# Phase 2 placement of the transpose and z product on the tensor engine, placement of the c2 split, and batched statistics at the tail

A Trainium2 kernel in raw Bass, reviewed for correctness before it was run.

## The reference

~~~python
import numpy as np
import jax
import jax.numpy as jnp
def _softmax(x, axis=-1):
    return jax.nn.softmax(x, axis=axis)
def _gelu(x):
    return jax.nn.gelu(x, approximate=True)
def _silu(x):
    return jax.nn.silu(x)
def _sigmoid(x):
    return jax.nn.sigmoid(x)
def _layernorm(x, axis=-1, eps=1e-05):
    m = jnp.mean(x, axis=axis, keepdims=True)
    v = jnp.var(x, axis=axis, keepdims=True)
    return (x - m) / jnp.sqrt(v + eps)
def _scatter_add(tgt, idx, src, axis=0):
    return tgt.at[idx].add(src)
def _segment_sum(src, seg, n):
    return jax.ops.segment_sum(src, seg, n)
kernel_name = 'mk_seq_postln_d1_jaxref_r8_44db34'
def setup_inputs(seed: int=0):
    np.random.seed(seed)
    _w = jnp.asarray
    def _L0_attn_setup():
        import jax, jax.numpy as jnp
        import numpy as np
        B, T, H, S, F, G = (2, 256, 512, 128, 1248, 6)
        GRAD_ORDER_MIN = 4
        THD = 2.5
        key = jax.random.key(seed)
        ks = jax.random.split(key, 9)
        sc = 0.02
        hidden_states = jax.random.normal(ks[0], (B, T, H), jnp.float32)
        up_w = jax.random.normal(ks[1], (S, H), jnp.float32) * sc
        gate_w = jax.random.normal(ks[2], (S, H), jnp.float32) / np.sqrt(H)
        local_point = jax.random.normal(ks[3], (S,), jnp.float32)
        local_approx_output = jax.random.normal(ks[4], (H, S), jnp.float32) * sc
        fuse_weight = jax.random.normal(ks[5], (H, S, G), jnp.float32) * sc
        discount_factor = jnp.asarray(np.cumsum(np.log(np.arange(1, G + 1, dtype=np.float64))), jnp.float32)
        ffn_gate_w = jax.random.normal(ks[6], (F, H), jnp.float32) * sc
        ffn_up_w = jax.random.normal(ks[7], (F, H), jnp.float32) * sc
        ffn_down_w = jax.random.normal(ks[8], (H, F), jnp.float32) * sc
        return {'hidden_states': hidden_states, 'up_w': up_w, 'gate_w': gate_w, 'local_point': local_point, 'local_approx_output': local_approx_output, 'fuse_weight': fuse_weight, 'discount_factor': discount_factor, 'ffn_gate_w': ffn_gate_w, 'ffn_up_w': ffn_up_w, 'ffn_down_w': ffn_down_w}
    _L0_attn_in = _L0_attn_setup()
    def _L0_ffn_setup():
        import jax, jax.numpy as jnp
        import numpy as np
        DIM = 512
        INTER = 1792
        SPARSITY = 32
        RANK = 16
        key = jax.random.key(seed)
        ks = jax.random.split(key, 5)
        B, T = (32, 1)
        x = jax.random.normal(ks[0], (B, T, DIM), dtype=jnp.float32)
        c1_w = jax.random.normal(ks[1], (RANK, DIM), dtype=jnp.float32) * (1.0 / np.sqrt(DIM))
        c2_w = jax.random.normal(ks[2], (INTER, RANK), dtype=jnp.float32) * (1.0 / np.sqrt(RANK))
        w1 = jax.random.normal(ks[3], (INTER, DIM), dtype=jnp.float32) * (1.0 / np.sqrt(DIM))
        w2t = jax.random.normal(ks[4], (INTER, DIM), dtype=jnp.float32) * (1.0 / np.sqrt(INTER))
        return {'x': x, 'c1_w': c1_w, 'c2_w': c2_w, 'w1': w1, 'w2t': w2t}
    _L0_ffn_in = _L0_ffn_setup()
    _d = {'L0_attn_hidden_states': _L0_attn_in['hidden_states'], 'L0_attn_up_w': _L0_attn_in['up_w'], 'L0_attn_gate_w': _L0_attn_in['gate_w'], 'L0_attn_local_point': _L0_attn_in['local_point'], 'L0_attn_local_approx_output': _L0_attn_in['local_approx_output'], 'L0_attn_fuse_weight': _L0_attn_in['fuse_weight'], 'L0_attn_discount_factor': _L0_attn_in['discount_factor'], 'L0_attn_ffn_gate_w': _L0_attn_in['ffn_gate_w'], 'L0_attn_ffn_up_w': _L0_attn_in['ffn_up_w'], 'L0_attn_ffn_down_w': _L0_attn_in['ffn_down_w'], 'L0_ffn_c1_w': _L0_ffn_in['c1_w'], 'L0_ffn_c2_w': _L0_ffn_in['c2_w'], 'L0_ffn_w1': _L0_ffn_in['w1'], 'L0_ffn_w2t': _L0_ffn_in['w2t']}
    _x0 = _d['L0_attn_hidden_states']
    _d['L0_attn_hidden_states'] = jax.random.normal(jax.random.fold_in(jax.random.key(seed), 1), (2, 1024, 512), dtype=_x0.dtype)
    del _x0
    return _d
def reference(L0_attn_hidden_states, L0_attn_up_w, L0_attn_gate_w, L0_attn_local_point, L0_attn_local_approx_output, L0_attn_fuse_weight, L0_attn_discount_factor, L0_attn_ffn_gate_w, L0_attn_ffn_up_w, L0_attn_ffn_down_w, L0_ffn_c1_w, L0_ffn_c2_w, L0_ffn_w1, L0_ffn_w2t):
    def _L0_attn_ref(hidden_states, up_w, gate_w, local_point, local_approx_output, fuse_weight, discount_factor, ffn_gate_w, ffn_up_w, ffn_down_w):
        import jax, jax.numpy as jnp
        import numpy as np
        B, T, H, S, F, G = (2, 256, 512, 128, 1248, 6)
        GRAD_ORDER_MIN = 4
        THD = 2.5
        approx_up = hidden_states @ up_w.T
        gate_pre = hidden_states @ gate_w.T
        delta = gate_pre - local_point
        neg_factor = jnp.where(delta > 0, 1.0, -1.0).astype(hidden_states.dtype)
        delta_abs = jnp.abs(delta)
        log_delta = jnp.log(delta_abs)
        keep = (delta_abs <= THD).astype(hidden_states.dtype)
        approx_out = approx_up @ local_approx_output.T
        for idx in range(G):
            m = idx + 1
            dterm = jnp.exp(log_delta * m - discount_factor[idx])
            if m % 2 == 1:
                dterm = dterm * neg_factor
            tmp = dterm * approx_up
            if m > GRAD_ORDER_MIN:
                tmp = tmp * keep
            approx_out = approx_out + tmp @ fuse_weight[:, :, idx].T
        ffn_out = jax.nn.silu(hidden_states @ ffn_gate_w.T) * (hidden_states @ ffn_up_w.T) @ ffn_down_w.T
        return approx_out + ffn_out
    def _L0_ffn_ref(x, c1_w, c2_w, w1, w2t):
        import jax, jax.numpy as jnp
        import numpy as np
        DIM = 512
        INTER = 1792
        SPARSITY = 32
        RANK = 16
        B, T, M = x.shape
        xf = x.reshape(B * T, M)
        inter = xf @ c1_w.T @ c2_w.T
        n_blocks = INTER // SPARSITY
        blk = inter.reshape(B * T, n_blocks, SPARSITY)
        idx = jnp.argmax(blk, axis=-1) + jnp.arange(0, INTER, SPARSITY)
        w1_g = w1[idx]
        w2_g = w2t[idx]
        h = jax.nn.relu(jnp.einsum('bkm,bm->bk', w1_g, xf))
        out = jnp.einsum('bk,bkm->bm', h, w2_g)
        return out.reshape(B, T, M)
    x = L0_attn_hidden_states
    x = _layernorm(x + _L0_attn_ref(x, L0_attn_up_w, L0_attn_gate_w, L0_attn_local_point, L0_attn_local_approx_output, L0_attn_fuse_weight, L0_attn_discount_factor, L0_attn_ffn_gate_w, L0_attn_ffn_up_w, L0_attn_ffn_down_w), axis=-1)
    x = _layernorm(x + _L0_ffn_ref(x, L0_ffn_c1_w, L0_ffn_c2_w, L0_ffn_w1, L0_ffn_w2t), axis=-1)
    return x
_drawn_inputs = setup_inputs
def setup_inputs(seed=0):
    import zlib
    import numpy as np
    out = dict(_drawn_inputs(seed))
    spreads = {}
    factors = {}
    for name, (base, spread) in spreads.items():
        noise = np.random.default_rng([zlib.crc32(name.encode()), seed]).standard_normal(out[name].shape)
        drawn = base * np.exp(spread * noise) if base else spread * noise
        out[name] = jnp.asarray(drawn.astype(out[name].dtype))
    for name, factor in factors.items():
        out[name] = (out[name] * factor).astype(out[name].dtype)
    return out
~~~

## The kernel before

This version passed the check below.

Parts that the change does not touch are left out, as marked.

~~~python
from contextlib import ExitStack, contextmanager
import concourse.bass as bass
from concourse import mybir
F32 = mybir.dt.float32
F16 = mybir.dt.float16
BF16 = mybir.dt.bfloat16
I32 = mybir.dt.int32
U8 = mybir.dt.uint8
ALU = mybir.AluOpType
ACT = mybir.ActivationFunctionType
AX = mybir.AxisListType
ABSMAX = bass.bass_isa.ReduceOp.absmax
P = 128
TOKENS, H, S, G = 2048, 512, 128, 6
F1, F2, RANK, SPARSITY = 1248, 1792, 16, 32
THD, EPS = 2.5, 1e-5
KC = H // P
GT = 512
GROUPS = TOKENS // GT
TPG = GT // P
C1 = -(-F1 // P)
C2 = F2 // P
U1, U2 = C1 // 2, C2 // 2
BLOCKS = F2 // SPARSITY
COPIES = P // RANK
PICK_COLS = 448
PICKS = F2 // PICK_COLS
PB = PICK_COLS // SPARSITY
BPC = P // SPARSITY
W2_SLOT, W1_SLOT = 2 * H, 3 * H
W2_AT = 0
AUX_AT = W2_AT + C2 * W2_SLOT
AUX_WORDS = 2048
W1_AT = AUX_AT + AUX_WORDS
BIG_WORDS = W1_AT + C1 * W1_SLOT
XT_AT = W2_AT
FUSE_AT = XT_AT + 2 * KC * GT
UG_AT = FUSE_AT + (G + 1) * H
TERM_AT = UG_AT + KC * 2 * S
DELTA_AT = TERM_AT + (G + 1) * GT
assert DELTA_AT + 3 * GT <= AUX_AT
TOP = 13
X1_SCALE = 2.0 ** 9
HID_SCALE = 2.0 ** -17
CONST_COLS = 6 + SPARSITY + P
MAX_ORDER = [("x", 0), ("c1", 0), ("x", 1), ("w", 0), ("x", 2), ("w", 1), ("x", 3), ("w", 2)]
LOWER = 2.0 ** 34
# ... lines 48 to 63 left out
def program(nc, x, x_t, ug_t, point, discount, fuse_t, w1_all, c1_rep, c2_rep, w2_all, consts, out):
    ctx = ExitStack()
    with ctx:
        def sb(name, shape, dt):
            return ctx.enter_context(nc.sbuf_tensor(name, shape, dt))
        def sem(name):
            return ctx.enter_context(nc.semaphore(name))
# ... lines 71 to 95 left out
        c1_part, c1_all, c1_exp, c1_scale, c1_inv = [sc[:, i:i + 1] for i in range(59, 64)]
        stats = small[:, 0:24].rearrange("p (t s) -> p t s", t=TPG)
        mv = small[:, 24:32].rearrange("p (t s) -> p t s", t=TPG)
        ve, y, ya = small[:, 32:36], small[:, 36:40], small[:, 40:44]
        def words(at, n):
            return big32[:, at:at + n]
        xt = [words(XT_AT + i * KC * GT, KC * GT) for i in range(2)]
        fuse = [words(FUSE_AT + m * H, H) for m in range(G + 1)]
# ... lines 104 to 108 left out
        def w1_part(s, k, part):
            at = 2 * W1_AT + k * 2 * H + part * H
            return lambda a, n: big16[:, bass.ds(s * (2 * W1_SLOT) + (at + a), n)]
        def w2_part(c, k, part):
            at = 2 * W2_AT + k * 2 * H + part * H
            return lambda a, n: big16[:, bass.ds(c * (2 * W2_SLOT) + (at + a), n)]
        def x_part16(g, part, kc, a=0, n=GT):
            return xs[:, bass.ds(g * (2 * KC * GT) + ((part * KC + kc) * GT + a), n)]
        act32 = [work32[:, j * GT:(j + 1) * GT] for j in range(2)]
        def act_part(pair, j, part, a=0, n=GT):
            return work[:, bass.ds((pair % 2) * (4 * GT) + (4 * GT + (2 * j + part) * GT + a), n)]
        c2_raw = work32[:, 0:F2]
        c2_round = work[:, 2 * F2:3 * F2].bitcast(BF16)
# ... lines 122 to 137 left out
        def bank(name):
            return ctx.enter_context(nc.psum_tensor(name, [P, 512], F32))
        pa, pb, pick_a, pick_b = bank("pa"), bank("pb"), bank("pick_a"), bank("pick_b")
        acc = [bank(f"acc{t}") for t in range(TPG)]
        pick_bank = [pick_a, pick_b]
        fuse_in = [sem(f"fuse_in{i}") for i in range(3)]
        vectors_in, small_in, c2_in = sem("vectors_in"), sem("small_in"), sem("c2_in")
# ... lines 145 to 159 left out
        vstep = sem("vstep")
        delta_ready, terms_ready, banks_added = sem("delta_ready"), sem("terms_ready"), sem("banks_added")
        max_part, x_scaled, w_scaled, xlo_ready = sem("max_part"), sem("x_scaled"), sem("w_scaled"), sem("xlo_ready")
        w1_lo, w2_lo, swiglu_ready = sem("w1_lo"), sem("w2_lo"), sem("swiglu_ready")
# ... lines 164 to 168 left out
        N1 = GROUPS * C1
        def added(phase, g, t):
            return TPG * (1 + GROUPS * phase) + TPG * g + (t + 1)
        act_passed, vector_passed, tensor_passed = sem("act_passed"), sem("vector_passed"), sem("tensor_passed")
        def apart(engine, passed):
            engine.sem_inc(passed, 1)
        block = ctx.enter_context(nc.Block())
# ... lines 176 to 220 left out
        def _(pe):
            def split_product(dst, weights, g, stop=True):
                apart(pe, tensor_passed)
                for kc in range(KC):
                    for wp, xp in ((0, 0), (0, 1), (1, 0)):
                        mm = nc.tensor.matmul(dst[:, :], weights(wp)(kc * P, P), x_part16(g, xp, kc),
                                              start=(kc == 0 and wp == xp), stop=(stop and kc == KC - 1 and wp == 1))
                return mm
            def second_product(pair, j, weights, first, last, done=None, free=None):
                for t in range(TPG):
                    if free is not None:
                        pe.wait_ge(banks_added, free(t))
                    if t == 0 or free is not None:
                        apart(pe, tensor_passed)
                    for ap, wp in ((0, 0), (0, 1), (1, 0)):
                        mm = nc.tensor.matmul(acc[t][:, :], act_part(pair, j, ap, t * P, P), weights(wp)(0, H),
# ... lines 237 to 240 left out
            def phase0(g, i):
# ... lines 242 to 248 left out
                for m in range(G + 1):
                    if m == 0:
                        pe.wait_ge(u_copied, g + 1)
                        pe.wait_ge(fuse_in[0], 16)
                        pe.wait_ge(banks_added, g * TPG + TPG)
                    else:
                        pe.wait_ge(terms_ready, g * G + m)
# ... lines 256 to 286 left out
            def unit1(g, u, tile=None, start=False):
                for j in range(2):
                    n = g * C1 + u * 2 + j
                    s = (C1 - 1 - j) - u * 2
                    if not (start and j == 0):
                        pe.wait_ge(silu_ready, n)
                    split_product(pa, lambda part: w1_part(s, 0, part), g).then_inc(gate_ready, 1)
                    if tile is not None:
                        if j == 1:
                            pe.wait_ge(score_used, tile * PICKS + (PICKS + 1))
                        scores(tile, 2 * j, pick_a)
                    if not (start and j == 0):
                        pe.wait_ge(swiglu_ready, n)
                    split_product(pb, lambda part: w1_part(s, 1, part), g).then_inc(up_ready, 1)
                    if tile is not None:
                        if j == 1:
                            pe.wait_ge(score_used, tile * PICKS + (PICKS + 2))
                        scores(tile, 2 * j + 1, pick_b)
            def down(g, u, kind, tile=None):
                before = g * U1 + u - 1
                for j in range(2):
# ... lines 308 to 310 left out
                    first, last = kind == "first" and j == 0, kind == "last" and j == 1
                    second_product(before, j, lambda part: w1_part(slot, 2, part), first, last,
                                   done=down_ready if last else None,
                                   free=(lambda t: added(1, g - 1, t)) if first else None)
                    if tile is not None:
                        if j == 0:
                            transposes(tile, pick_a, tile * PICKS + 3)
                        else:
                            z_product(tile, g - 1, u - 1, pick_b, tile * PICKS + 4)
            pe.wait_ge(xlo_ready, GROUPS)
            pe.wait_ge(c1_lo, 1)
# ... lines 322 to 327 left out
            def group1(g, picks):
                t = (lambda u: (g - 1) * TPG + (u - 1)) if picks else (lambda u: None)
                unit1(g, 1)
                down(g, 1, "first", t(1))
                with pe.Fori(2, U1) as u:
                    unit1(g, u, t(u - 1))
                    down(g, u, "middle", t(u))
            group1(0, False)
            unit1(1, 0)
# ... lines 337 to 342 left out
            def second2(g, u, kind, after_first):
                before = g * U2 + u - 1
                for j in range(2):
                    c = (u - 1) * 2 + j if kind != "last" else C2 - 2 + j
                    pe.wait_ge(act_lo, N1 + before * 2 + j + 1)
                    first, last = kind == "first" and j == 0, kind == "last" and j == 1
                    second_product(before + GROUPS * U1, j, lambda part: w2_part(c, 1, part), first, last,
                                   done=sparse_ready if last else None,
                                   free=(lambda t: added(2, g - 1, t)) if first else None)
                    if j == 0:
                        after_first()
            def hidden(dst, c, g, unit, j):
                apart(pe, tensor_passed)
                split_product(dst, lambda part: w2_part(c, 0, part), g, stop=False)
                if j == 0:
                    pe.wait_ge(mask_ready, unit + 1)
                for t in range(TPG):
                    mm = nc.tensor.matmul(dst[:, t * P:(t + 1) * P], mask[:, (t * 2 + j) * P:(t * 2 + j + 1) * P],
                                          lower16, start=False, stop=(t == TPG - 1))
                mm.then_inc(hid_ready, 1)
            def unit2(g, u, after_first, after_hidden, after_third, kind, start=False, by_tile=False):
                for j, dst in enumerate((pa, pb)):
                    n = g * C2 + u * 2 + j
                    if not start:
                        pe.wait_ge(act_hi, N1 + n - 1)
                    hidden(dst, u * 2 + j, g, g * U2 + u, j)
                    (after_first, after_hidden)[j]()
                if kind == "phase 1":
                    before = GROUPS * U1 - 1
                    for j in range(2):
                        pe.wait_ge(act_lo, before * 2 + j + 1)
                        second_product(before, j, lambda part: w1_part(1 - j, 2, part), False, j == 1,
                                       done=down_ready if j else None)
                        if j == 0:
                            after_third()
                    return
                second2(g, u, kind, after_third)
            pe.wait_ge(w2_lo, 2 * C2 + 2)
            pe.wait_ge(silu_ready, N1)
            pe.wait_ge(swiglu_ready, N1)
            def none():
                pass
            def s(tile, k):
                def go():
                    if k >= 2:
                        pe.wait_ge(score_used, tile * PICKS + (PICKS + k - 1))
                    scores(tile, k, pick_bank[k % 2])
                return go
            tile = (GROUPS - 1) * TPG - 1
            def first_two():
                s(tile, 0)()
                s(tile, 1)()
            unit2(0, 0, first_two, s(tile, 2), s(tile, 3), "phase 1", start=True)
            def z2(tile):
                return lambda: z_product(tile, GROUPS - 1, tile - (GROUPS - 1) * TPG, pick_b, tile * PICKS + 4)
            with pe.Fori(0, 2) as g:
                for i in range(2):
                    tile = g * 2 + ((GROUPS - 1) * TPG + i)
                    if i == 0:
                        unit2(g, 1, none, none, none, "first")
                        transposes(tile, pick_a, tile * PICKS + 3)
                    unit2(g, 3 * i + 2, z2(tile), none, s(tile, 0), "middle")
                    unit2(g, 3 * i + 3, s(tile, 1), none, s(tile, 2), "middle")
                    if i == 0:
                        unit2(g, 4, s(tile, 3), none, none, "middle")
                        transposes(tile + 1, pick_a, tile * PICKS + (PICKS + 3))
                    else:
                        unit2(g + 1, 0, s(tile, 3), none, none, "last")
            for g in (2, 3):
                unit2(g, 1, none, none, none, "first")
                with pe.Fori(2, U2) as u:
                    unit2(g, u, none, none, none, "middle")
                if g == 2:
                    unit2(3, 0, none, none, none, "last")
            before = GROUPS * U2 - 1
            pe.wait_ge(act_lo, N1 + before * 2 + 2)
            for t in range(TPG):
                for j in range(2):
                    for ap, wp in ((0, 0), (0, 1), (1, 0)):
                        mm = nc.tensor.matmul(acc[t][:, :], act_part(before + GROUPS * U1, j, ap, t * P, P),
                                              w2_part(C2 - 2 + j, 1, wp)(0, H), start=False, stop=(j == 1 and ap == 1))
                mm.then_inc(sparse_ready, 1)
        @block.scalar
        def _(act):
            act.wait_ge(vectors_in, 16 * 2)
            def copy_u(g):
                act.wait_ge(u_ready, g + 1)
                act.activation(term[0], pa[:, :], ACT.Copy).then_inc(u_copied, 1)
            act.activation(factor, disc_sb[:, :], ACT.Exp, scale=-1.0).then_inc(factor_ready, 1)
            act.wait_ge(factor_ready, 1)
            for m in range(1, G + 1):
                act.wait_ge(fuse_in[1 + (m > 3)], 16)
                if m == 3:
                    copy_u(0)
                act.activation(fuse[m], fuse[m], ACT.Copy, scale=factor[:, m - 1:m]).then_inc(fuse_scaled, 1)
            def x_hi(g, i):
                act.wait_ge(x_scaled, g + 1)
                act.activation(xs[:, bass.ds(g * (2 * KC * GT), KC * GT)], xt[i], ACT.Copy,
                               scale=x_scale[:, bass.ds(g, 1)]).then_inc(xhi_ready, 1)
            def w1_high(d0, d1):
                for d in range(d0, d1):
                    s = C1 - 1 - d
                    for k in range(3):
                        if d:
                            act.wait_ge(w1_lo, 3 * (d - 1) + k + 1)
                        act.activation(w1_part(s, k, 0)(0, H), w1_raw[:, s * W1_SLOT + k * H:s * W1_SLOT + (k + 1) * H],
                                       ACT.Copy, scale=w_scale[:, 0:1]).then_inc(w1_hi, 1)
            for g in range(GROUPS):
                if g:
                    copy_u(g)
                x_hi(g, g % 2)
                if g == 0:
                    act.wait_ge(c1_scaled, 1)
                    act.activation(c1_parts[:, 0:KC * P], c1_raw, ACT.Copy, scale=c1_scale).then_inc(c1_hi, 1)
                if g == 2:
# ... lines 458 to 460 left out
            def swiglu(g, u, start=False, tile=None, weights=None):
                pair = g * U1 + u
                for j in range(2):
                    n = g * C1 + u * 2 + j
                    act.wait_ge(gate_ready, n + 1)
                    if not start:
                        act.wait_ge(act_lo, n - 1)
                    apart(act, act_passed)
                    act.activation(act32[j], pa[:, :], ACT.Silu, scale=gate_out[:, bass.ds(g, 1)]).then_inc(silu_ready, 1)
                    if weights is not None and j == 1:
                        w2_high(weights + 1, weights + 2)
                    act.wait_ge(swiglu_ready, n + 1)
                    apart(act, act_passed)
                    act.activation(act_part(pair, j, 0), act32[j], ACT.Copy).then_inc(act_hi, 1)
                    if weights is not None and j == 0:
                        w2_high(weights, weights + 1)
                    if tile is not None:
                        if j == 0:
                            x1_high(tile)
                        else:
                            x1t_copy(g - 1, u - 1, pick_a)
                if weights is not None:
                    w2_high(weights + W2_FIRST, min(weights + W2_UNIT, C2))
            def x1_high(tile):
                act.wait_ge(x1_ready, tile + 1)
                apart(act, act_passed)
                act.activation(x1_part[0], rows[:, bass.ds(tile, 1), :].rearrange("p a m -> p (a m)"), ACT.Copy,
                               scale=X1_SCALE).then_inc(x1_hi, 1)
            def x1t_copy(g, t, src):
                act.wait_ge(x1t_ready, g * TPG + (t + 1))
                apart(act, act_passed)
                dst = xs[:, bass.ds(g * (2 * KC * GT), 2 * KC * GT)].rearrange("p (k t) -> p k t", k=2 * KC)
                act.activation(dst[:, :, bass.ds(t * P, P)], src[:, :].bitcast(F16).rearrange("p (k t) -> p k t", k=2 * KC),
                               ACT.Copy).then_inc(x1t_copied, 1)
            def w2_high(c0, c1):
                act.wait_ge(w_scaled, 2)
                with act.Fori(c0, c1) as c:
                    for k in range(2):
                        act.wait_ge(w2_lo, c * 2 + (k + 1))
                        apart(act, act_passed)
                        act.activation(w2_part(c, k, 0)(0, H), big32[:, bass.ds(c * W2_SLOT + (W2_AT + W2_SLOT + k * H), H)],
                                       ACT.Copy, scale=w_scale[:, 1:2]).then_inc(w2_hi, 1)
# ... lines 503 to 514 left out
            def hidden(g, u, t=None):
                for j in range(2):
                    n = g * C2 + u * 2 + j
                    act.wait_ge(hid_ready, n + 1)
                    act.wait_ge(act_lo, N1 + n - 1)
                    apart(act, act_passed)
                    act.activation(act32[j], (pa, pb)[j][:, :], ACT.Relu, scale=HID_SCALE)
                    act.activation(act_part(GROUPS * U1 + g * U2 + u, j, 0), (pa, pb)[j][:, :], ACT.Relu,
                                   scale=HID_SCALE).then_inc(act_hi, 1)
                if t is not None:
                    x1_high(t + (GROUPS - 1) * TPG)
                    x1t_copy(GROUPS - 1, t, pick_a)
            with act.Fori(0, 2) as g:
                hidden(g, 0)
# ... lines 529 to 555 left out
        def _(dve):
            v = nc.vector
            steps = Steps(dve, vstep)
            step, settle = steps.did, steps.settle
            dve.sem_inc(banks_added, TPG)
            dve.sem_inc(score_used, PICKS)
            dve.sem_inc(w2_lo, 2)
            def power_scales(m, e, s, inv, signal):
# ... lines 564 to 570 left out
            def take_tile(tile, t, scalar):
                r = rows[:, bass.ds(tile, 1), :].rearrange("p a m -> p (a m)")
                v.scalar_tensor_tensor(out=r, in0=acc[t][:, :], scalar=scalar, in1=r,
                                       op0=ALU.mult, op1=ALU.add).then_inc(banks_added, 1)
            def small_constants():
                dve.wait_ge(small_in, 16 * 2)
                step(v.tensor_copy(ident16[:, :], ident32))
                step(v.tensor_copy(rev16[:, :], const_sb[:, 6:6 + SPARSITY]))
            def stack_c2():
                dve.wait_ge(c2_in, 16)
                for i in range(3):
# ... lines 582 to 612 left out
                dve.wait_ge(w_scaled, 1)
                dve.wait_ge(x_scaled, GROUPS)
                settle()
                step(v.tensor_scalar(gate_out, x_inv, w_inv[:, 0:1], None, ALU.mult))
                step(v.tensor_scalar(up_out, x_scale, w_scale[:, 0:1], 2.0 ** -59, ALU.mult, ALU.mult))
                settle()
                step(v.scalar_tensor_tensor(out=spare, in0=gate_out, scalar=2.0 ** 59, in1=gate_out, op0=ALU.mult, op1=ALU.mult))
                settle()
                step(v.tensor_scalar(down_out, spare, w_inv[:, 0:1], None, ALU.mult))
                settle()
            for g in range(GROUPS):
                i = g % 2
                if g == 0:
                    for kc in range(KC):
                        dve.wait_ge(first_in[kc], 32)
                else:
                    dve.wait_ge(xt_in[i], 16 * ((g + 1) // 2))
                v.tensor_reduce(x_part[:, g:g + 1], xt[i], axis=AX.X, op=ALU.max,
                                apply_absolute_value=True).then_inc(max_part, 1)
                dve.wait_ge(vectors_in, 16 * 2)
                dve.wait_ge(delta_pre_ready, g + 1)
                v.tensor_scalar(delta, pb[:, :], point_sb[:, 0:1], None, ALU.subtract).then_inc(delta_ready, 1)
                dve.wait_ge(delta_ready, g + 1)
                dve.wait_ge(u_copied, g + 1)
                v.tensor_tensor(term[1], term[0], delta, ALU.mult).then_inc(terms_ready, 1)
                step(v.scalar_tensor_tensor(out=keep, in0=delta, scalar=-THD, in1=delta, op0=ALU.is_ge, op1=ALU.mult))
                settle()
                step(v.scalar_tensor_tensor(out=delta_keep, in0=delta, scalar=THD, in1=keep, op0=ALU.is_le, op1=ALU.mult))
                for m in range(2, G + 1):
                    dve.wait_ge(terms_ready, g * G + m - 1)
                    if m == 5:
                        settle()
                    v.tensor_tensor(term[m], term[m - 1], delta_keep if m == 5 else delta, ALU.mult).then_inc(terms_ready, 1)
                    if m == 3:
                        dve.wait_ge(max_ready, MAX_ORDER.index(("x", g)) + 1)
                        power_scales(x_all[:, g:g + 1], x_exp[:, g:g + 1], x_scale[:, g:g + 1], x_inv[:, g:g + 1], x_scaled)
                dve.wait_ge(xhi_ready, g + 1)
                lo = xs[:, ((g * 2 + 1) * KC) * GT:((g * 2 + 2) * KC) * GT]
                hi = xs[:, (g * 2 * KC) * GT:((g * 2 + 1) * KC) * GT]
                v.scalar_tensor_tensor(out=lo, in0=xt[i], scalar=x_scale[:, g:g + 1], in1=hi,
                                       op0=ALU.mult, op1=ALU.subtract).then_inc(xlo_ready, 1)
                if g == 0:
                    small_constants()
                    v.tensor_reduce(c1_part, c1_raw, axis=AX.X, op=ALU.max, apply_absolute_value=True).then_inc(max_part, 1)
                    dve.wait_ge(max_ready, 2)
                    power_scales(c1_all, c1_exp, c1_scale, c1_inv, c1_scaled)
                    dve.wait_ge(c1_hi, 1)
                    v.scalar_tensor_tensor(out=c1_parts[:, KC * P:2 * KC * P], in0=c1_raw, scalar=c1_scale,
                                           in1=c1_parts[:, 0:KC * P], op0=ALU.mult, op1=ALU.subtract).then_inc(c1_lo, 1)
                if g == 1:
                    stack_c2()
                    weights_max(0, w1_raw, w1_in, 0)
                if g == 2:
                    weights_max(1, w1_raw, w1_in, 1)
                    scale_phase1()
                    w1_low(0, W1_EARLY)
                if g == 3:
                    scale_phase1_sums()
                    w1_low(W1_EARLY, C1 - 1)
                dve.wait_ge(rows_in[g], 16)
                for t in range(TPG):
                    dve.wait_ge(taylor_ready, g * TPG + t + 1)
                    take_tile(g * TPG + t, t, 1.0)
            w1_low(C1 - 1, C1)
            dve.wait_ge(w1_lo, 3 * C1)
            step(v.tensor_scalar(lower16, ident32, -LOWER, None, ALU.mult))
            def swiglu(g, u, j):
                n = g * C1 + u * 2 + j
                dve.wait_ge(up_ready, n + 1)
                dve.wait_ge(silu_ready, n + 1)
                v.scalar_tensor_tensor(out=act32[j], in0=pb[:, :], scalar=up_out[:, bass.ds(g, 1)], in1=act32[j],
                                       op0=ALU.mult, op1=ALU.mult).then_inc(swiglu_ready, 1)
            def row(g, t):
                return rows[:, bass.ds(g * TPG + t, 1), :].rearrange("p a m -> p (a m)")
            def take(g, ready, scalar, tiles=range(TPG)):
                for t in tiles:
                    dve.wait_ge(ready, g * TPG + (t + 1))
                    take_tile(g * TPG + t, t, scalar)
            def moments(g, phase, tiles=range(TPG)):
                for t in tiles:
                    dve.wait_ge(banks_added, added(phase, g, t))
                    apart(dve, vector_passed)
                    step(v.bn_stats(stats[:, t, :], row(g, t)))
                settle()
                apart(dve, vector_passed)
                for t in tiles:
                    step(v.bn_aggr(mv[:, t, :], stats[:, t, :]))
            def normalise(g, signal, tiles=range(TPG)):
                at = slice(tiles[0], tiles[-1] + 1)
                ve_, y_, ya_ = ve[:, at], y[:, at], ya[:, at]
                settle()
                step(v.tensor_scalar(ve_, mv[:, at, 1], EPS, None, ALU.add))
                settle()
                step(v.tensor_scalar(ya_.bitcast(I32), ve_.bitcast(I32), 1, None, ALU.logical_shift_right))
                settle()
                step(v.tensor_scalar(y_.bitcast(I32), ya_.bitcast(I32), -1.0, float(0x5F3759DF), ALU.mult, ALU.add))
                settle()
                for _ in range(NEWTON):
                    step(v.scalar_tensor_tensor(out=ya_, in0=y_, scalar=-0.5, in1=y_, op0=ALU.mult, op1=ALU.mult))
                    settle()
                    step(v.tensor_tensor(ya_, ya_, ve_, ALU.mult))
                    settle()
                    step(v.scalar_tensor_tensor(out=y_, in0=ya_, scalar=1.5, in1=y_, op0=ALU.add, op1=ALU.mult))
                    settle()
                for t in tiles:
                    v.tensor_scalar(row(g, t), row(g, t), mv[:, t, 0:1], y[:, t:t + 1],
                                    ALU.subtract, ALU.mult).then_inc(signal, 1)
            NEWTON = 3
            NORM_STEPS = 2 * TPG + 3 + 3 * NEWTON
            def x1_low(tile):
                dve.wait_ge(x1_hi, tile + 1)
                v.scalar_tensor_tensor(out=x1_part[1], in0=rows[:, bass.ds(tile, 1), :].rearrange("p a m -> p (a m)"),
                                       scalar=X1_SCALE, in1=x1_part[0], op0=ALU.mult, op1=ALU.subtract).then_inc(x1_lo, 1)
            def stack_z(tile, src):
                dve.wait_ge(z_ready, tile + 1)
                z = src[:, 0:P]
                step(v.tensor_copy(z_hi, z))
                settle()
                step(v.tensor_tensor(z_rest, z, z_hi, ALU.subtract))
                settle()
                step(v.tensor_copy(z_mid, z_rest))
                settle()
                step(v.tensor_tensor(z_rest, z_rest, z_mid, ALU.subtract))
                settle()
                step(v.tensor_scalar(z_stack, z_rest, slice_mask[2], None, ALU.mult))
                settle()
                step(v.scalar_tensor_tensor(out=z_stack, in0=z_mid, scalar=slice_mask[1], in1=z_stack, op0=ALU.mult, op1=ALU.add))
                settle()
                v.scalar_tensor_tensor(out=z_stack, in0=z_hi, scalar=slice_mask[0], in1=z_stack,
                                       op0=ALU.mult, op1=ALU.add).then_inc(z_stacked, 1)
            Z_STEPS, PICK_STEPS = 6, 3
            def pick(tile, k, src):
                q = tile * PICKS + k
                b = k % 2
                s = src[:, 0:PICK_COLS].rearrange("p (b j) -> p b j", j=SPARSITY)
# ... lines 748 to 752 left out
                v.tensor_tensor(h, s, block_max[b].unsqueeze(2).broadcast_to([P, PB, SPARSITY]), ALU.is_equal).then_inc(score_used, 1)
                dve.wait_ge(score_used, PICKS + q + 1)
                step(v.tensor_tensor(r, h, rev16[:, :].unsqueeze(1).broadcast_to([P, PB, SPARSITY]), ALU.mult))
                settle()
# ... lines 757 to 788 left out
            def unit1(g, u, tile, nxt=None):
                stack_z(tile, pick_b)
                pick(tile, 0, pick_a)
                swiglu(g, u, 0)
                pick(tile, 1, pick_b)
                if nxt is not None:
                    x1_low(nxt)
                pick(tile, 2, pick_a)
                swiglu(g, u, 1)
                pick(tile, 3, pick_b)
            TILE_STEPS = Z_STEPS + PICKS * PICK_STEPS
            def group1(g):
                moments(g - 1, 1)
                swiglu(g, 1, 0)
                normalise(g - 1, x1_ready)
# ... lines 804 to 820 left out
                                winner[:, bass.ds(g * TPG, TPG), bass.ds(u * (2 * BPC), 2 * BPC)].unsqueeze(3).broadcast_to(shape),
                                ALU.not_equal).then_inc(mask_ready, 1)
            tile = (GROUPS - 1) * TPG - 1
            settle()
            dve.wait_ge(up_ready, N1)
            make_mask(0, 0)
            stack_z(tile, pick_b)
            for k in range(PICKS):
                pick(tile, k, pick_bank[k % 2])
            make_mask(0, 1)
            take(GROUPS - 1, down_ready, down_out[:, GROUPS - 1:GROUPS])
            def picked_units(g, norm):
                for i in range(2):
                    tile = g * 2 + ((GROUPS - 1) * TPG + i)
                    if i == 0:
                        norm()
                    else:
                        make_mask(g, 3 * i + 1)
                        pick(tile - 1, 3, pick_b)
                    x1_low(tile)
                    make_mask(g, 3 * i + 2)
                    stack_z(tile, pick_b)
                    pick(tile, 0, pick_a)
                    make_mask(g, 3 * i + 3)
                    pick(tile, 1, pick_b)
                    pick(tile, 2, pick_a)
                make_mask(g + 1, 0)
                pick(tile, 3, pick_b)
                make_mask(g + 1, 1)
                take(g, sparse_ready, hid_out)
            def norm_phase1():
                moments(GROUPS - 1, 1)
                normalise(GROUPS - 1, x1_ready)
            def norm_phase2(g):
                moments(g, 2)
                normalise(g, rows_out)
            picked_units(0, norm_phase1)
            picked_units(1, lambda: norm_phase2(0))
            settle()
            for g in (2, 3):
                norm_phase2(g - 1)
                with dve.Fori(2, U2) as u:
                    make_mask(g, u)
                if g == 2:
                    make_mask(3, 0)
                    make_mask(3, 1)
                    take(2, sparse_ready, hid_out)
            for t in range(TPG):
                take(3, sparse_ready, hid_out, [t])
                moments(3, 2, [t])
            normalise(3, rows_out)
INPUTS = ["x", "x_t", "ug_t", "point", "discount", "fuse_t", "w1_all", "c1_rep", "c2_rep", "w2_all", "consts"]
def constants():
    import numpy as np
    c = np.zeros((P, CONST_COLS), np.float32)
    for p in range(P):
        piece = p // RANK
        c[p, piece // 3] = 1
        c[p, 3 + piece % 3] = 1
    c[:, 6:6 + SPARSITY] = np.arange(SPARSITY, 0, -1)
    c[:, 6 + SPARSITY:] = np.eye(P)
    return c
def kernel(L0_attn_hidden_states, L0_attn_up_w, L0_attn_gate_w, L0_attn_local_point, L0_attn_local_approx_output,
           L0_attn_fuse_weight, L0_attn_discount_factor, L0_attn_ffn_gate_w, L0_attn_ffn_up_w, L0_attn_ffn_down_w,
           L0_ffn_c1_w, L0_ffn_c2_w, L0_ffn_w1, L0_ffn_w2t):
    import numpy as np
    import concourse.bacc as bacc
    from concourse import mybir as _mybir
    from concourse.bass_utils import run_bass_kernel_spmd
    a = np.asarray
    X = a(L0_attn_hidden_states).reshape(TOKENS, H)
    def chunks_first(w):
        return w.reshape(-1, P, KC, P).transpose(3, 0, 2, 1)
    def padded(w, axis):
        pad = [(0, 0), (0, 0)]
        pad[axis] = (0, C1 * P - F1)
        return np.pad(w, pad)
    gate, up = (chunks_first(padded(a(w), 0)).reshape(P, C1, H) for w in (L0_attn_ffn_gate_w, L0_attn_ffn_up_w))
    down = padded(a(L0_attn_ffn_down_w), 1).T.reshape(C1, P, H).transpose(1, 0, 2)
    w1 = chunks_first(a(L0_ffn_w1)).reshape(P, C2, H)
    w2 = a(L0_ffn_w2t).reshape(C2, P, H).transpose(1, 0, 2)
    fuse = np.concatenate([a(L0_attn_local_approx_output)[:, :, None], a(L0_attn_fuse_weight)], axis=2)
    ug = np.concatenate([a(L0_attn_up_w), a(L0_attn_gate_w)], axis=0)
    arrays = {
        "x": X,
        "x_t": X.T.reshape(KC, P, TOKENS).transpose(1, 0, 2),
        "ug_t": ug.T.reshape(KC, P, 2 * S).transpose(1, 0, 2).reshape(P, -1),
        "point": a(L0_attn_local_point).reshape(S, 1),
        "discount": np.tile(a(L0_attn_discount_factor).reshape(1, G), (P, 1)),
        "fuse_t": fuse.transpose(1, 2, 0).reshape(S, -1),
        "w1_all": np.stack([gate, up, down], axis=2).reshape(P, -1),
        "c1_rep": np.tile(a(L0_ffn_c1_w).T.reshape(KC, P, RANK).transpose(1, 0, 2), (1, 1, COPIES)).reshape(P, -1),
        "c2_rep": np.tile(a(L0_ffn_c2_w).T, (COPIES, 1)),
        "w2_all": np.stack([w1, w2], axis=2).reshape(P, -1),
        "consts": constants(),
    }
    arrays = {k: np.ascontiguousarray(v) for k, v in arrays.items()}
    nc = bacc.Bacc("TRN2", target_bir_lowering=False, num_devices=1)
    args = [nc.dram_tensor(f"in_{k}", arrays[k].shape, F32, kind="ExternalInput").ap() for k in INPUTS]
    args.append(nc.dram_tensor("out_0", (TOKENS, H), F32, kind="ExternalOutput").ap())
    program(nc, *args)
    r = run_bass_kernel_spmd(nc, [{f"in_{k}": v for k, v in arrays.items()}], core_ids=[0])
    return r.results[0]["out_0"].reshape(a(L0_attn_hidden_states).shape)
~~~

## The change

The change takes dependent work off the critical path without altering any arithmetic. On the tensor engine, each remaining tile's transposes now run after a unit's first hidden product, and its z product after the second. Hidden matmuls can thus cover the wait for x1 and for the copy out of PSUM. The c2 split moves from the second token group to the first on the vector engine. The last group takes row statistics tile by tile and aggregates all four tiles at once.

~~~diff
--- before.py
+++ after.py
@@ -392,21 +392,21 @@
             def first_two():
                 s(tile, 0)()
                 s(tile, 1)()
             unit2(0, 0, first_two, s(tile, 2), s(tile, 3), "phase 1", start=True)
+            def t2(tile):
+                return lambda: transposes(tile, pick_a, tile * PICKS + 3)
             def z2(tile):
                 return lambda: z_product(tile, GROUPS - 1, tile - (GROUPS - 1) * TPG, pick_b, tile * PICKS + 4)
             with pe.Fori(0, 2) as g:
                 for i in range(2):
                     tile = g * 2 + ((GROUPS - 1) * TPG + i)
                     if i == 0:
                         unit2(g, 1, none, none, none, "first")
-                        transposes(tile, pick_a, tile * PICKS + 3)
-                    unit2(g, 3 * i + 2, z2(tile), none, s(tile, 0), "middle")
+                    unit2(g, 3 * i + 2, t2(tile), z2(tile), s(tile, 0), "middle")
                     unit2(g, 3 * i + 3, s(tile, 1), none, s(tile, 2), "middle")
                     if i == 0:
                         unit2(g, 4, s(tile, 3), none, none, "middle")
-                        transposes(tile + 1, pick_a, tile * PICKS + (PICKS + 3))
                     else:
                         unit2(g + 1, 0, s(tile, 3), none, none, "last")
             for g in (2, 3):
                 unit2(g, 1, none, none, none, "first")
@@ -658,10 +658,10 @@
                     power_scales(c1_all, c1_exp, c1_scale, c1_inv, c1_scaled)
                     dve.wait_ge(c1_hi, 1)
                     v.scalar_tensor_tensor(out=c1_parts[:, KC * P:2 * KC * P], in0=c1_raw, scalar=c1_scale,
                                            in1=c1_parts[:, 0:KC * P], op0=ALU.mult, op1=ALU.subtract).then_inc(c1_lo, 1)
+                    stack_c2()
                 if g == 1:
-                    stack_c2()
                     weights_max(0, w1_raw, w1_in, 0)
                 if g == 2:
                     weights_max(1, w1_raw, w1_in, 1)
                     scale_phase1()
@@ -689,11 +689,15 @@
                     dve.wait_ge(ready, g * TPG + (t + 1))
                     take_tile(g * TPG + t, t, scalar)
             def moments(g, phase, tiles=range(TPG)):
                 for t in tiles:
-                    dve.wait_ge(banks_added, added(phase, g, t))
-                    apart(dve, vector_passed)
-                    step(v.bn_stats(stats[:, t, :], row(g, t)))
+                    row_stats(g, phase, t)
+                aggregate(tiles)
+            def row_stats(g, phase, t):
+                dve.wait_ge(banks_added, added(phase, g, t))
+                apart(dve, vector_passed)
+                step(v.bn_stats(stats[:, t, :], row(g, t)))
+            def aggregate(tiles=range(TPG)):
                 settle()
                 apart(dve, vector_passed)
                 for t in tiles:
                     step(v.bn_aggr(mv[:, t, :], stats[:, t, :]))
@@ -866,9 +870,10 @@
                     make_mask(3, 1)
                     take(2, sparse_ready, hid_out)
             for t in range(TPG):
                 take(3, sparse_ready, hid_out, [t])
-                moments(3, 2, [t])
+                row_stats(3, 2, t)
+            aggregate()
             normalise(3, rows_out)
 INPUTS = ["x", "x_t", "ug_t", "point", "discount", "fuse_t", "w1_all", "c1_rep", "c2_rep", "w2_all", "consts"]
 def constants():
     import numpy as np
~~~

## The check

The check is the build for the chip, then a run in the instruction-level simulator with its race detector on. The run must end, and the outputs must be finite and agree with the reference within bounds. The ways it can end:

A. it passes
B. a data race: two accesses to the same memory (SBUF, PSUM or DRAM) that nothing orders, a PSUM bank conflict among them
C. a semaphore race: a wait that different increments can meet, or an increment or clear that is not ordered with a wait and can change what the wait sees
D. deadlock or hang: instructions wait on each other for ever, whether the build finds the cycle, the simulator stops, or the run times out
E. NaN or inf turns up in an output or on the way
F. wrong values: finite, but they differ from the reference by more than the check allows
G. a read of memory that was never written or still holds another tile's data, or an access out of bounds
H. the build refuses the kernel: no space, an operand or instruction that the hardware rules do not allow, or a check of the builder such as low-precision accumulation
I. the chip stops the program with an error

## The review, before the run

**Tensor and scalar order, the main risk.** `unit2(g, 3*i+2, t2(tile), z2(tile), s(tile, 0), "middle")` now puts `hidden(j=0)` ahead of the transposes. A cycle would need that `hidden` to depend on the transposes.
- Take g=0, unit 2, n=4. It waits for `act_hi >= N1+3`, which is unit 1's j=0 on ScalarE.
- It also waits for `mask_ready >= 3`. VectorE issues `x1_low(tile)` before `make_mask(g, 2)`, and `x1_low` needs only `x1_hi`.
- ScalarE's `hidden(g, u, t)` runs `x1_high` after both halves of its unit and before blocking in `x1t_copy`. With `t` passed at unit 1, no step up to the mask needs a transpose.
- `hidden(j=1)` has n=5 and needs `act_hi >= N1+4`, which is unit 1's second half and already done while ScalarE sits in `x1t_copy`.
- The z product then waits on the copy, which the transposes have released. `stack_z` follows `make_mask(g, 2)`, and `j=1` needs no new mask.
- For i=1, `make_mask(g, 4)`, `pick(tile-1, 3)`, `x1_low(tile)`, `make_mask(g, 5)` feed unit 5 the same way. `pick(tile-1, 3)` needs only `s(tile, 3)`, issued in unit 4.
- The calls with `t` are elided. The old order rules out unit 2, because ScalarE would wait for unit 2's products while the transposes ahead of them waited for it. Placement after units 1 and 4 fits the symmetric schedule.

**Counts.** The old second call used `tile*PICKS + (PICKS+3)` for `tile+1`. The new `t2` gives `(tile+1)*PICKS + 3`, the same value. For tile 12 this is 51: 4 initial credits plus 47 picks, ending at `pick(11, 2)`, the last reader of `pick_a`. The z product's 52 is `pick(11, 3)` on `pick_b`. Two tiles over two trips still cover 12 to 15 once each.

**Banks and buffers.**
- `pick_a` holds the transposes until `x1t_copy`. `s(tile, 0)` overwrites it only after the z product, which consumes that copy.
- `pa` and `pb` accumulation groups are complete before either callback runs, and the callbacks use other banks.
- `x1_part` is rewritten by the next `x1_high` only after ScalarE has waited for the previous `x1t_ready`.
- `x1t_copy` writes group 3 of `xs`. Hidden products in this loop read groups 0 to 2.
- `act_part` double buffering is unaffected: `hid_ready` for unit u still follows unit u-2's second product.

**Moved c2 split.** `stack_c2()` follows `small_constants()`, which waits for the constants, and keeps its own `c2_in` wait. `c2_raw` and `c2_round` lie in `work`. The visible phase 0 code does not otherwise touch it, and phase 1 reuse comes later than before. The steps are outside any loop, so `settle` counts shift consistently. Scores need `z_stacked`, which still follows it.

The least trusted place is the elided issue of the c2 DMA. If its queue sits behind a wait for group 1's `xlo_ready` or `max_part`, VectorE would now block before producing that. The buffer needs nothing freed and c2 was wanted before w1, so an early load is likely.

**Tail.** `row_stats(3, 2, t)` waits for `added(2, 3, t) = 49+t`; total `banks_added` is 4+48 = 52, so t=3 is met. `stats` has four slots of six words, so no tile overwrites another. `aggregate()` settles before `bn_aggr`, and `normalise` settles before using `mv`. There are still eight steps, and `NORM_STEPS` remains 20 for the callers in loops. `moments` calls helpers defined later in the same scope, but it is only invoked after both exist.

**Numerics.** The operations and operands are unchanged; no new read is uninitialised.

Chances: A 87%, B 3%, C 1%, D 6%, E 0.5%, F 1%, G 0.5%, H 0.7%, I 0.3%.

Forecast: A

## The result

The version passed the check.

## Which parts matter

Each of these was run through the same check:

- the change without its part at lines 403 to 404 (from `transposes(tile, pick_a, tile * PICKS + 3)`) of the kernel before: deadlocked ("DeadlockException: Deadlock detected! / simulate(): machine quiescent with 17 timeline(s) still parked — deadlock: /   core 0 I-6274: parked on SemWait { wait: SyncWait { sync_type: semaphore, id: 127, ant_name: Some("x1t_ready"), wait_mode: sem_ge_reg, wait_value: None, wait_reg: Some("Activation_tmp_6262") }, receive_overhead_ns: 4 }")

## Why

**What the left-out run says.** The new loop rests on two edits that belong together. Before the change, the tensor engine called `transposes(tile, pick_a, tile * PICKS + 3)` under `if i == 0` after unit 1, and `transposes(tile + 1, pick_a, tile * PICKS + (PICKS + 3))` after unit 4. The change deletes both and makes `t2(tile)` the first callback of `unit2(g, 3 * i + 2, ...)`, which runs for both values of `i`.

With the part at lines 403 to 404 left out, the first old call stays and, as the part is described, the second is still deleted. Only the `i == 0` tiles are then transposed.

The printed waiter fits this. In code order ScalarE's `hidden(g, u, t)` does its two Relu halves, calls `x1_high`, and then waits in `x1t_copy` with `act.wait_ge(x1t_ready, g * TPG + (t + 1))`. For tile 13 (g = 3, t = 1) the threshold is 14, and tile 12 brings the count to 13, taking one increment per tile. The next `transposes` in the tensor program is tile 14's, in the second trip. It stands behind tile 13's z product, which consumes the copy that ScalarE has not made (its waits are in omitted lines), so the signal never comes. The message does not print the tile, so the number is inferred.

**Why hidden work may go ahead of the transposes.** In trip g = 0, unit 2 has n = 4 and 5, so `pe.wait_ge(act_hi, N1 + n - 1)` asks for N1+3 and N1+4. Those are the two Relu halves of unit 1 (n = 2 and 3), which precede `x1_high` and `x1t_copy` in ScalarE's order, provided `t` is passed at unit 1. On VectorE `x1_low(tile)` stands before `make_mask(g, 3 * i + 2)` and waits only for `x1_hi`. So, as far as the printed lines show (part of `make_mask` is omitted), `hidden` needs nothing that comes after the transposes.

Had ScalarE passed `t` at unit 2, it would wait for that unit's second hidden product before `x1_high`. The tensor engine, earlier in its own order, would wait in `hidden(j=0)` for the mask, which VectorE makes only after `x1_low`: a cycle (not run). The calls are in omitted lines, and the pass fits a place before unit 2.

**Thresholds.** Tile 13 now waits for 13·4+3 = 55, the same value the old call gave from tile 12. Keeping the old `PICKS + 3` form with the new `tile` would ask for 59. Only 4 + 52 = 56 exist before tile 13's own picks, which need its scores, so it would hang (not run).

**Banks.** For tile 12 the value 51 is 4 + 47, ending at `pick(11, 2)`, the last reader of `pick_a`. The callbacks write `pick_a` and `pick_b`. Groups in `pa` and `pb` are closed by `stop=(t == TPG - 1)` before each callback. The open sums sit in `acc`, so no start flag in a pick bank reaches them.

**c2 split.** `stack_c2()` still follows `small_constants()` and still waits for `c2_in`. A load held behind group 1 work that itself needs VectorE would have blocked VectorE for ever. The pass shows it is not held so.

**Tail.** `row_stats(3, 2, t)` waits for 49+t, and the last value, 52, equals 4 + 3·16. `stats` holds four slots of six columns, and `aggregate()` begins with `settle()` before any `bn_aggr`.

**Not settled.** No run isolates the c2 move or the tail. The bodies of `transposes`, `z_product` and `scores` are omitted. No timing is shown.

## On a chip

The Trainium skill's page "PSUM — Partial Sum Buffer" says that two engines on the same bank and quadrant at once end the run with status 1004 and can corrupt data. By the code, the moved work writes `pick_a` and `pick_b`, and ScalarE's Relu halves read `pa` and `pb`. The pick banks have readers too: ScalarE reads `pick_a` in `x1t_copy` after its wait on `x1t_ready`, and VectorE reads both in its picks, which the `score_used` thresholds count. No new overlap is visible in the printed lines, but no chip run is shown. Whether the new order saves time on a chip is likewise not shown.

## The review in hindsight

The review was right. The step that decided it was to ask what a cycle would need and then to list the needs of `hidden` in numbers: `act_hi >= N1+3` and `N1+4`, and the mask, which VectorE makes after an `x1_low` that needs only `x1_hi`. None of these comes after that tile's transposes.

For the omitted ScalarE calls it used the passing earlier version to rule out unit 2, which is sound because the old order would have hung there too.

It also checked that "Two tiles over two trips still cover 12 to 15 once each." That is the count the left-out run breaks: with only the even tiles transposed, ScalarE parks on `x1t_ready`.

Its least trusted place, the issue of the c2 load, was a fair choice given the omitted lines, and the pass closed it for the simulator.

## What to carry to other kernels

When a producer call moves from two unrolled places into one shared place, count its signals per tile against the consumer's waits: here, with the shared call left out, the consumer parked on `x1t_ready` for ever. When independent work is moved ahead of a producer, list every wait of the moved work and check that each is met by something earlier in its own engine's order than any wait that depends on that producer, following the waits of that something in turn. Recompute thresholds written relative to a loop's tile whenever the tile variable changes meaning.
